# A change to a kernel

A Trainium2 kernel in raw Bass. Each change is traced through the code before it is run; then its result is given, and at the end why.

## The inputs

The reference program's inputs, by name, type and shape:

~~~text
x: float32 [32, 100, 256]
ctx_768: float32 [32, 361, 192]
L0_attn_mu_x: float32 [256]
L0_attn_W_x1: float32 [160, 256]
L0_attn_W_x2: float32 [256, 160]
L0_attn_x_bias: float32 [5, 256]
L0_attn_W_r: float32 [128, 256]
L0_attn_W_k: float32 [128, 256]
L0_attn_W_v: float32 [256, 256]
L0_attn_W_g: float32 [256, 256]
L0_attn_A_w: float32 [64, 256]
L0_attn_B_w: float32 [128, 64]
L0_attn_b_w: float32 [128]
L0_attn_bonus: float32 [4, 32]
L0_attn_gn_weight: float32 [256]
L0_attn_gn_bias: float32 [256]
L0_attn_W_o: float32 [256, 256]
L0_xattn_Wq: float32 [256, 256]
L0_xattn_bq: float32 [256]
L0_xattn_Wk: float32 [192, 256]
L0_xattn_bk: float32 [256]
L0_xattn_Wv: float32 [192, 256]
L0_xattn_bv: float32 [256]
L0_xattn_Wo: float32 [256, 256]
L0_xattn_bo: float32 [256]
L0_ffn_Wr: float32 [8, 256]
L0_ffn_W1: float32 [8, 1024, 256]
L0_ffn_W2: float32 [8, 256, 512]
~~~

## The kernel

This version passes the check below. Parts that the changes do not touch are left out, as marked.

~~~python
from contextlib import ExitStack
import concourse.bass as bass
from concourse import mybir
ALU = mybir.AluOpType
ACT = mybir.ActivationFunctionType
AX = mybir.AxisListType
F32 = mybir.dt.float32
BF16 = mybir.dt.bfloat16
U8 = mybir.dt.uint8
U32 = mybir.dt.uint32
I32 = mybir.dt.int32
BATCH, T, D = 32, 100, 256
EPS = 1e-5
G = 4
GROUPS = BATCH // G
GT = G * T
CC = D // 128
RH, RK, RV = 4, 32, 64
TP = 128
BRANCHES = 5
LEVELS = 8
S = 361
KC = 96
NH = 16
KEYS = (121, 120, 120)
KEY0 = (0, 121, 241)
WIDE = 128
Q_OVER = WIDE - 100
K_OVER = KEY0[2] + WIDE - S
CLAMP = 10000.0
E = 8
F = 512
FC = F // 128
EXPERT_TILES = BATCH * T // 128
TILES = (2 * BATCH * T + E * 127) // 128
CAP = BATCH * T
SPARE = TILES - 2 * BATCH * T // 128
SLOTS = E * CAP + SPARE * 128
# ... lines 39 to 44 stand in the diff
        eng.wait_ge(semaphore, count)
def stage_mixer(nc, w, x, x1, slot_rows, out, filled):
    with ExitStack() as ctx:
        def sb(name, shape, dt=F32):
            return ctx.enter_context(nc.sbuf_tensor(name, shape, dt))
        def sem(name):
            return ctx.enter_context(nc.semaphore(name))
# ... lines 52 to 68 left out
        ident = sb("ident", [T, T])
# ... lines 70 to 86 left out
        total = sb("total", [128, 2, G * TP // 2])
# ... lines 88 to 100 left out
        bank_l = [ctx.enter_context(nc.psum_tensor(f"bank_l{i}", [128, 512], F32)) for i in range(2)]
# ... lines 102 to 104 left out
        consts = sem("consts")
        waited = sem("waited")
# ... lines 107 to 151 left out
        gated = sem("gated")
# ... lines 153 to 161 left out
        CONSTS = 10
        LORA_BANK = (0, 1, 2, 3, 1, 2, 0, 1, 3, 0)
        COLS = (T, 50, 50, 48, 48, 48, 64, T - 64)
# ... lines 165 to 182 left out
        block = ctx.enter_context(nc.Block())
# ... lines 184 to 650 left out
            def weigh(g, p):
                pe.wait_ge(attn_done, (g + 1) * START[LEVELS])
                pe.wait_ge(val_done, (g + 1) * 2)
                after(pe, x1_done, 2 * g)
                for i in range(2):
                    for j in (2 * i, 2 * i + 1):
                        for h in range(RH):
                            mm = pe.matmul(bank_t[i][0:T, (j % 2) * D + h * RV:(j % 2) * D + (h + 1) * RV],
                                           attn[:, j, h, :], val[:, p, j, h * RV:(h + 1) * RV], start=True, stop=True)
                    mm.then_inc(o_summed, 1)
# ... lines 661 to 698 left out
def every_batch(body):
    for b in range(BATCH):
# ... lines 701 to 707 stand in the diff
        def sem(name):
            return ctx.enter_context(nc.semaphore(name))
# ... lines 710 to 719 left out
        power = sb("xpower", [T, 1])
# ... lines 721 to 727 stand in the diff
        xn = sb("xxn", [T, D])
# ... lines 729 to 731 left out
        q_part = sb("q_part", [128, 3, CC, T], BF16)
# ... lines 733 to 740 stand in the diff
        neg_diag = sb("neg_diag", [T, 2, 4, T], BF16)
        prob = sb("prob", [128, 2, 3, 4 * T])
        r_den = sb("r_den", [T, NH])
        ot = sb("ot", [128, 4 * T])
        heads = sb("heads", [T, D])
# ... lines 746 to 750 left out
        before = sb("before", [T, T])
        ones = sb("rones", [T, T])
        iota_e = sb("iota_e", [T, E])
        token = sb("token", [T, BATCH])
        iota_full = sb("iota_full", [1, EXPERT_TILES])
        iota_tile = sb("iota_tile", [1, TILES])
# ... lines 757 to 766 left out
        pairs = sb("pairs", [T, 2, E])
        earlier = sb("earlier", [T, 2, E])
# ... lines 769 to 771 left out
        n_rows = sb("n_rows", [1, E])
        n_tiles = sb("n_tiles", [1, E])
        end_tile = sb("end_tile", [1, E])
        skip = sb("skip", [1, E])
# ... lines 776 to 781 stand in the diff
        bank_o = ctx.enter_context(nc.psum_tensor("bank_o", [128, 512], F32))
        bank_m = ctx.enter_context(nc.psum_tensor("bank_m", [128, 512], F32))
        names = ("w_loaded consts waited sp_waited kv_loaded stats_done mv_done eps_added rstd_done xn_done "
                 "xn_turned xn_t_done q_summed q_done q_high q_rest q_mid q_low q_stacked "
                 "k_summed k_done k_high k_rest k_mid k_low k_stacked v_summed v_done "
                 "s_summed max_done neg_done diag_done st_summed clipped shifted exp_done pv_summed "
                 "ot_done back_turned den_done heads_done heads_turned heads_t_done out_summed bias_added "
# ... lines 789 to 795 stand in the diff
         k_summed, k_done, k_high, k_rest, k_mid, k_low, k_stacked, v_summed, v_done,
         s_summed, max_done, neg_done, diag_done, st_summed, clipped, shifted, exp_done, pv_summed,
         ot_done, back_turned, den_done, heads_done, heads_turned, heads_t_done, out_summed, bias_added,
# ... lines 799 to 815 stand in the diff
                if not isinstance(count, int) or count > 0:
                    sp.wait_ge(semaphore, count)
                    sp.sem_inc(sp_waited, 1)
            def load(b, p):
                until(kv_loaded, 16 * b)
                until(v_done, 3 * (b - 1))
                sp.dma_start(kv[:, p], w["ctx_t"][bass.ds(b, 1)].rearrange("o (c p) n -> p (o c) n", c=2)
                             ).then_inc(kv_loaded, 16)
# ... lines 824 to 834 stand in the diff
                until(k_high, CC * b + 1)
                keys((0, 2, 5), 0, 0)
                until(k_mid, CC * b + 1)
# ... lines 838 to 852 left out
            for tile, src in WEIGHTS:
                sp.dma_start(tile[:], src).then_inc(w_loaded, 16)
# ... lines 855 to 857 left out
            def keep(b):
                until(out_stored, 16 * b)
                until(x_done, b + 1)
                sp.dma_start(out[bass.ds(b * T, T), :], x1[:, b, :] if isinstance(b, int) else
                             x1[:, bass.ds(b, 1), :].rearrange("p o d -> p (o d)")).then_inc(out_stored, 16)
# ... lines 863 to 868 stand in the diff
                if more_than(b, 2):
# ... lines 870 to 874 left out
                if p == 1:
                    n = 2 * i + q // 2
                    sp.dma_start(w1[:, bass.ds(n, 1), :], w["w1"][:, bass.ds(n, 1), :]).then_inc(w1_loaded, 16)
                    if not (isinstance(b, int) and b < 4):
                        load_w2(n - 2)
# ... lines 880 to 901 stand in the diff
            pool.tensor_scalar(b_q4[:], b_q[:], 0.25, None, ALU.mult).then_inc(consts, 1)
            pool.wait_ge(consts, CONSTS)
            def norm(b):
                pool.wait_ge(mv_done, b + 1)
                after(pool, xn_done, b)
                pool.tensor_tensor(rstd[:, 0:1], mean_var[:, 1:2], eps[:], ALU.add).then_inc(eps_added, 1)
# ... lines 908 to 991 left out
            def body(b, q, i):
# ... lines 993 to 1022 left out
                if sends:
                    send(h, hp, 1, 1)
# ... lines 1025 to 1030 stand in the diff
            for j in range(2):
# ... lines 1032 to 1044 stand in the diff
            def keys(b, c):
# ... lines 1046 to 1048 left out
                act.activation(kf[:, c], bank_m[:, 0:S], ACT.Identity, bias=b_k[:, c:c + 1]).then_inc(k_done, 1)
            def keys_high(b, c):
# ... lines 1051 to 1053 left out
                act.activation(k_part[:, 0, c], kf[:, c], ACT.Copy).then_inc(k_high, 1)
# ... lines 1055 to 1082 left out
            def values(b, p, c):
                act.wait_ge(v_summed, 3 * b + max(c + 1, 2))
                act.activation(val[0:KEYS[c], p, c, 0:17 * NH].rearrange("p (h d) -> p h d", d=17)[:, :, 0:16],
                               bank_v[0:KEYS[c], (c % 2) * D:(c % 2 + 1) * D].rearrange("p (h d) -> p h d", d=16),
                               ACT.Copy).then_inc(v_done, 1)
# ... lines 1088 to 1123 left out
            def body(b, q, i):
                first = isinstance(b, int) and b == 0
                routed = not (isinstance(b, int) and b < 2)
                for t in range(4):
# ... lines 1128 to 1149 left out
                    if more_than(b, 2) and t == 2:
                        turned(b + 2)
                    if more_than(b, 2) and t == 3:
                        queries(b + 2)
# ... lines 1154 to 1167 stand in the diff
            def stream(b):
                return x1[:, b, :] if isinstance(b, int) else x1[:, bass.ds(b, 1), :].rearrange("p o d -> p (o d)")
            def moments(b):
# ... lines 1171 to 1173 left out
                dve.sem_inc(waited, 1)
# ... lines 1175 to 1224 left out
            def place(h, hp):
                dve.wait_ge(counted, h + 1)
                dve.wait_ge(hot_done, h + 1)
                dve.sem_inc(waited, 1)
                dve.tensor_tensor(chosen[:], one_hot[:], bank_m[0:T, 0:2 * E].rearrange("p (j e) -> p j e", j=2
                                  ).unsqueeze(2).to_broadcast([T, 2, 2, E]), ALU.mult).then_inc(chosen_done, 1)
                dve.wait_ge(chosen_done, h + 1)
                dve.tensor_reduce(slot_f[:], chosen[:], AX.X, ALU.add).then_inc(slot_f_done, 1)
# ... lines 1233 to 1261 stand in the diff
                dve.tensor_tensor(stream(b), resid[:, p], bank_m[0:T, 0:D], ALU.add).then_inc(x_done, 1)
# ... lines 1263 to 1268 left out
            def body(b, q, i):
                p, more = q % 2, more_than(b, 1)
                for t in range(4):
# ... lines 1272 to 1289 left out
                    if t == 2 and p == 1 and b >= 3:
# ... lines 1291 to 1307 stand in the diff
            pe.wait_ge(consts, CONSTS)
# ... lines 1309 to 1317 left out
            def turn(b):
                pe.wait_ge(xn_done, b + 1)
                after(pe, v_done, 3 * b)
                for c in range(CC):
                    mm = pe.transpose(bank_v[:, c * T:(c + 1) * T], xn[:, c * 128:(c + 1) * 128], ident[0:T, 0:T])
                mm.then_inc(xn_turned, 1)
# ... lines 1324 to 1330 left out
            def values(b, p, c):
                if c == 0:
                    pe.wait_ge(q_done, CC * (b + 1))
                if c == 2:
                    pe.wait_ge(v_done, 3 * b + 2)
                for i in range(2):
                    mm = pe.matmul(bank_v[0:KEYS[c], (c % 2) * D:(c % 2 + 1) * D],
                                   kv[:, p, i, KEY0[c]:KEY0[c] + KEYS[c]], w_v[:, i], start=(i == 0), stop=(i == 1))
                mm.then_inc(v_summed, 1)
            def scores(b, r, t, pair):
# ... lines 1341 to 1343 left out
                    pe.wait_ge(q_stacked, Q_STACKED * (b + 1))
# ... lines 1345 to 1360 stand in the diff
                if c == 0:
# ... lines 1362 to 1366 left out
            def weigh(b, p, t):
# ... lines 1368 to 1376 left out
            def back_turn(b, reader, count):
                pe.wait_ge(ot_done, b + 1)
                pe.wait_ge(reader, count)
                for t in range(4):
                    mm = pe.transpose(bank_m[0:T, t * 128:(t + 1) * 128], ot[:, t * T:(t + 1) * T], ident[:])
                mm.then_inc(back_turned, 1)
            def out_turn(b):
                pe.wait_ge(heads_done, b + 1)
                for c in range(CC):
                    mm = pe.transpose(bank_m[:, c * T:(c + 1) * T], heads[:, c * 128:(c + 1) * 128], ident[0:T, 0:T])
                mm.then_inc(heads_turned, 1)
            def out_project(b):
                pe.wait_ge(heads_t_done, CC * (b + 1))
                for c in range(CC):
                    mm = pe.matmul(bank_m[0:T, 0:D], heads_t[:, c], w_o[:, c], start=(c == 0), stop=(c == CC - 1))
                mm.then_inc(out_summed, 1)
            def turn3(b, q, reader, count, bank=bank_m):
                pe.wait_ge(xn3_done, b + 1)
                pe.wait_ge(reader, count)
                for c in range(CC):
                    mm = pe.transpose(bank[:, c * T:(c + 1) * T], row[:, q // 2, q % 2, 0, c * 128:(c + 1) * 128],
                                      ident[0:T, 0:T])
                mm.then_inc(xn3_turned, 1)
            def route(b, bank=bank_m):
                pe.wait_ge(xn3_t_done, b + 1)
                for c in range(CC):
                    mm = pe.matmul(bank[0:T, 0:E], xn3_t[:, c], w_router[:, c], start=(c == 0), stop=(c == CC - 1))
                mm.then_inc(l_summed, 1)
            def count(h, reader, n):
                pe.wait_ge(earlier_done, h + 1)
                pe.wait_ge(reader, n)
                pe.matmul(bank_m[0:T, 0:2 * E], before[:], pairs[:].rearrange("p j e -> p (j e)"), start=True,
# ... lines 1409 to 1418 stand in the diff
                keys(b, b, 1)
# ... lines 1420 to 1425 left out
            def body(b, q, i):
# ... lines 1427 to 1429 left out
                for t in range(4):
# ... lines 1431 to 1468 left out
                    if t == 1 and not first:
                        out_project(b - 1)
                    if more2 and t == 2:
# ... lines 1472 to 1652 stand in the diff
            return ctx.enter_context(nc.sbuf_tensor(name, shape, dt))
        shared = sb("residual", [128, BATCH, D])
        x1, w2 = shared[0:T], shared[:]
        ident = sb("xident", [128, 128])
        tile_expert = sb("tile_expert", [1, TILES], I32)
        tile_row = sb("tile_row", [1, TILES], I32)
        slot_rows = nc.dram_tensor("slot_rows", (SLOTS, ROW), F32, kind="Internal").ap()
        filled = ctx.enter_context(nc.semaphore("filled"))
        out_stored = ctx.enter_context(nc.semaphore("out_stored"))
        w1_loaded = ctx.enter_context(nc.semaphore("w1_loaded"))
# ... lines 1663 to 1671 stand in the diff
def padded(a, rows, cols):
# ... lines 1673 to 1680 left out
        half = 1 << (lv - 1)
# ... lines 1682 to 1692 left out
        rows = (b % 4) * lr
# ... lines 1694 to 1722 left out
        "iota_tile": np.arange(TILES, dtype=np.float32)[None, :],
# ... lines 1724 to 1738 left out
    result = run_bass_kernel_spmd(nc, [{f"in_{n}": a for n, a in arrays.items()}], core_ids=[0])
    return result.results[0]["out"][:BATCH * T].reshape(BATCH, T, D)
~~~

## The check

Each version is built for the chip and then run in the instruction-level simulator with its race detector on. The run must end, and the outputs must be finite and agree with the reference within bounds. A version can fail by a data race, a semaphore race, a deadlock, NaN or inf, wrong values, a read of memory that it has not written, or a refusal by the build. The simulator fills memory that was never written with NaN and refuses most reads of bytes that still belong to an earlier tile. The race detector takes semaphore waits and drains, with what follows from them, as order. Queue order serves between TensorE's matmuls and transposes, except in the row-tile case below; on another engine it does not order a compute instruction's write after an earlier compute instruction's read, whatever the distance. It also counts as data races, when nothing orders them, two engines on one PSUM bank and 32-partition quadrant, reads included; two matmuls from different row tiles of one tiling mode into one bank and quadrant; and two Pool instructions in which different Q7 cores both read or both write the same 16 partitions, the cores being counted from each operand's start partition. A wait on an engine's compute instruction covers its earlier compute instructions. Most reads of SBUF or PSUM bytes last written under another tensor's name are refused, padding included.

## Change 1, to the kernel above

~~~diff
--- before.py
+++ after.py
@@ -39,6 +39,8 @@
 FILLS = 9
 ROW = D + 2
 PADS = 128
+FIRST = 12
+assert 2 * (BATCH * T - 4 * T) // 2 - 7 * 127 >= 128 * FIRST
 assert CAP % 128 == 0 and SLOTS % (128 * FILLS) == 0 and 2 * E == BATCH // 2
 def after(eng, semaphore, count):
     if not isinstance(count, int) or count > 0:
@@ -701,7 +703,8 @@
         body(b, b % 4, b // 4)
 def more_than(b, n):
     return not isinstance(b, int) or b + n < BATCH
-def stage_attention(nc, w, x1, w1, w1_loaded, w2, w2_loaded, ident, slot_rows, out, out_stored, tile_expert, tile_row):
+def stage_attention_experts(nc, w, x1, w1, w1_loaded, w2, w2_loaded, ident, slot_rows, out, out_stored, tile_expert,
+                            tile_row):
     with ExitStack() as ctx:
         def sb(name, shape, dt=F32):
             return ctx.enter_context(nc.sbuf_tensor(name, shape, dt))
@@ -721,7 +724,6 @@
         eps = sb("xeps", [T, 1])
         w_router = sb("w_router", [128, CC, E])
         b_q4 = sb("xb_q4", [128, CC])
-        kv = sb("kv", [KC, 2, 2, S])
         stats = sb("xstats", [T, 6])
         mean_var = sb("xmean_var", [T, 2])
         rstd = sb("xrstd", [T, 2])
@@ -733,8 +735,6 @@
         kf = sb("kf", [128, CC, S])
         kr = sb("kr", [128, CC, S])
         k_part = sb("k_part", [128, 3, CC, S], BF16)
-        q_st = sb("q_st", [96, 3, NH * T + Q_OVER], BF16)
-        k_st = sb("k_st", [96, 3, NH * S + K_OVER], BF16)
         val = sb("xval", [128, 2, 3, 17 * NH + 15])
         neg_raw = sb("neg_raw", [T, NH])
         neg_max = sb("neg_max", [T, NH], BF16)
@@ -776,6 +776,29 @@
         past = sb("past", [1, TILES, E])
         expert_f = sb("expert_f", [1, TILES])
         row_f = sb("row_f", [1, TILES])
+        used = sb("used", [1, E])
+        used_rows = sb("used_rows", [1, E + 1])
+        cap_used = sb("cap_used", [1, E])
+        row_base = sb("row_base", [1, TILES])
+        q_st, k_st = [None] * 3, [None] * 3
+        q_st[1] = sb("q_st1", [96, NH * T + Q_OVER], BF16)
+        k_st[1] = sb("k_st1", [96, NH * S + K_OVER], BF16)
+        with ExitStack() as dead:
+            for place in (2, 0):
+                k_st[place] = dead.enter_context(nc.sbuf_tensor(f"k_st{place}", [96, NH * S + K_OVER], BF16))
+                q_st[place] = dead.enter_context(nc.sbuf_tensor(f"q_st{place}", [96, NH * T + Q_OVER], BF16))
+            kv = dead.enter_context(nc.sbuf_tensor("kv", [KC, 2, 2, S], F32))
+        U = 3
+        R = 6
+        rows = sb("rows", [128, R, ROW])
+        target = sb("target", [128, R], I32)
+        rows_t = sb("rows_t", [128, U, CC, 128])
+        silu = sb("silu", [128, U, F])
+        hidden = sb("hidden", [128, U, F])
+        hidden_t = sb("hidden_t", [128, U, FC, 128])
+        result = sb("result", [128, U, D])
+        w1_of = w1.rearrange("p (e c) f -> p e c f", c=CC)
+        w2_of = w2.rearrange("p (e f) d -> p e f d", f=FC)
         bank_s = ctx.enter_context(nc.psum_tensor("bank_s", [128, 2, 512], F32))
         bank_st = ctx.enter_context(nc.psum_tensor("bank_st", [128, 3, 512], F32))
         bank_v = ctx.enter_context(nc.psum_tensor("bank_v", [128, 512], F32))
@@ -789,7 +812,9 @@
                  "x_done stats3_done mv3_done eps3_added rstd3_done xn3_done xn3_turned xn3_t_done l_summed "
                  "offset_done offset3_done top_done index_done index_f_done gap_done gap_exp_done den_done3 first_done hot_done pairs_done "
                  "earlier_done earlier_next counted chosen_done slot_f_done slots_done row_copied token_done "
-                 "weight0_done weights_done scattered0 scattered1 totalled pool_waited step")
+                 "weight0_done weights_done scattered0 scattered1 totalled pool_waited step "
+                 "loaded turned rows_t_done summed silu_done hidden_done h_turned hidden_t_done y_summed result_done "
+                 "added target_done pe_waited")
         sems = {n: sem("x_" + n) for n in names.split()}
         (w_loaded, consts, waited, sp_waited, kv_loaded, stats_done, mv_done, eps_added, rstd_done, xn_done,
          xn_turned, xn_t_done, q_summed, q_done, q_high, q_rest, q_mid, q_low, q_stacked,
@@ -799,17 +824,30 @@
          x_done, stats3_done, mv3_done, eps3_added, rstd3_done, xn3_done, xn3_turned, xn3_t_done, l_summed,
          offset_done, offset3_done, top_done, index_done, index_f_done, gap_done, gap_exp_done, den_done3, first_done, hot_done, pairs_done,
          earlier_done, earlier_next, counted, chosen_done, slot_f_done, slots_done, row_copied, token_done,
-         weight0_done, weights_done, scattered0, scattered1, totalled, pool_waited, step) = sems.values()
+         weight0_done, weights_done, scattered0, scattered1, totalled, pool_waited, step,
+         loaded, turned, rows_t_done, summed, silu_done, hidden_done, h_turned, hidden_t_done, y_summed, result_done,
+         added, target_done, pe_waited) = sems.values()
         WEIGHTS = [(w_q, w["xq"]), (w_k, w["xk"]), (w_v, w["xv"]), (w_o, w["xo"]), (b_q, w["xbq"]),
                    (b_k, w["xbk"]), (b_v, w["xbv"]), (b_o, w["xbo"]), (ident, w["ident128"]),
                    (w_router, w["router"]), (before, w["before"]), (iota_e, w["iota_e"]), (token, w["token"]),
                    (iota_full, w["iota_full"]), (iota_tile, w["iota_tile"])]
-        CONSTS = 12
+        CONSTS = 17
+        FIRST_MAP = 14
+        ALL_MAP = FIRST_MAP + 4 + 6 + 4 + 4
         SENT = 4 * 16
         scattered = (scattered0, scattered1)
         Q_STACKED = 6 * 16
         K_STACKED = 6 * CC * 16
+        ebank_v = (bank_st[:, 0], bank_st[:, 1])
+        ebank_g = (bank_st[:, 2], bank_s[:, 0])
+        ebank_x, ebank_y, ebank_h = bank_s[:, 1], bank_v, bank_o
         block = ctx.enter_context(nc.Block())
+        def later_tiles(eng, body):
+            with eng.Fori(FIRST // R, TILES // R) as k:
+                for i in range(R):
+                    body(R * k + i, i % R, i % 2)
+            for i in range(TILES - TILES % R, TILES):
+                body(i, i % R, i % 2)
         @block.sync
         def _(sp):
             def until(semaphore, count):
@@ -824,11 +862,11 @@
             def stack(b, r):
                 def queries(slots, parts):
                     for slot in slots:
-                        heads = q_st[16 * slot:16 * slot + 16, r, 0:NH * T].rearrange("p (h n) -> p h n", h=8)
+                        heads = q_st[r][16 * slot:16 * slot + 16, 0:NH * T].rearrange("p (h n) -> p h n", h=8)
                         sp.dma_start(heads, q_part[:, parts].rearrange("p c n -> p (c n)")).then_inc(q_stacked, 16)
                 def keys(slots, parts, c):
                     for slot in slots:
-                        heads = k_st[16 * slot:16 * slot + 16, r, 0:NH * S].rearrange("p (h c n) -> p h c n", h=8, c=CC)
+                        heads = k_st[r][16 * slot:16 * slot + 16, 0:NH * S].rearrange("p (h c n) -> p h c n", h=8, c=CC)
                         sp.dma_start(heads[:, :, c], k_part[:, parts, c]).then_inc(k_stacked, 16)
                 until(st_summed, 12 * (b - 2))
                 until(s_summed, 8 * (b - 2))
@@ -863,6 +901,7 @@
             def load_w2(n):
                 until(out_stored, 32 * (n + 1))
                 until(xn3_done, 2 * (n + 1))
+                until(w2_loaded, 16 * n)
                 sp.dma_start(w2[:, bass.ds(2 * n, 2), :], w["w2"][:, bass.ds(2 * n, 2), :]).then_inc(w2_loaded, 16)
             def body(b, q, i):
                 p = q % 2
@@ -880,22 +919,40 @@
             every_batch(body)
             keep(BATCH - 2)
             load_w2(BATCH // 2 - 2)
+            def row_tile(i, r):
+                at = sp.value_load(tile_row[0:1, bass.ds(i, 1)], min_val=0, max_val=SLOTS - 128)
+                until(result_done, i - R + 1)
+                until(loaded, 16 * i)
+                sp.dma_start(rows[:, r], slot_rows[bass.ds(at, 128), :]).then_inc(loaded, 16)
+            until(step, FIRST_MAP)
+            for hp in range(2):
+                until(scattered[hp], SENT * (BATCH // 4 - 1))
+            for i in range(R):
+                row_tile(i, i)
             keep(BATCH - 1)
             load_w2(BATCH // 2 - 1)
+            for i in range(R, FIRST):
+                row_tile(i, i % R)
+            until(step, ALL_MAP)
+            for hp in range(2):
+                until(scattered[hp], SENT * BATCH // 4)
+            later_tiles(sp, lambda i, r, bank: row_tile(i, r))
             until(out_stored, 16 * BATCH)
         @block.gpsimd
         def _(pool):
             pool.memset(power[:], -0.5).then_inc(consts, 1)
             pool.memset(eps[:], EPS).then_inc(consts, 1)
             pool.memset(ones_b[:], 1.0).then_inc(consts, 1)
-            pool.memset(q_st[:, :, NH * T:], 0.0).then_inc(consts, 1)
-            pool.memset(k_st[:, :, NH * S:], 0.0).then_inc(consts, 1)
+            for place in range(3):
+                pool.memset(q_st[place][:, NH * T:], 0.0).then_inc(consts, 1)
+                pool.memset(k_st[place][:, NH * S:], 0.0).then_inc(consts, 1)
             pool.memset(val[:], 0.0).then_inc(consts, 1)
             pool.wait_ge(w_loaded, 16 * len(WEIGHTS))
             pool.memset(ones[:], 1.0).then_inc(consts, 1)
             pool.memset(minus[:], -1.0).then_inc(consts, 1)
             pool.memset(earlier[:], 0.0).then_inc(consts, 1)
-            pool.wait_ge(consts, 9)
+            pool.memset(used_rows[:], 0.0).then_inc(consts, 1)
+            pool.wait_ge(consts, CONSTS - 3)
             pool.memset(val[:, :, :, 0:17 * NH].rearrange("p a c (h d) -> p (a c) h d", d=17)[:, :, :, 16:17],
                         1.0).then_inc(consts, 1)
             pool.tensor_copy(ident_b[:], ident[0:T, 0:T]).then_inc(consts, 1)
@@ -1025,6 +1082,14 @@
                 if more_than(b, 1):
                     diag(b + 1, 0)
             every_batch(body)
+            def add(i, r):
+                pool.wait_ge(target_done, i + 1)
+                pool.wait_ge(result_done, i + 1)
+                after(pool, added, 16 * i)
+                pool.sem_inc(pool_waited, 1)
+                pool.indirect_dma_start(
+                    out=out, out_offset=bass.IndirectOffsetOnAxis(ap=target[:, r:r + 1], axis=0),
+                    in_=result[:, r % U], in_offset=None, compute_op=ALU.add).then_inc(added, 16)
             last = BATCH // 2 - 1
             tag(last - 1, 0)
             count_on(last - 1)
@@ -1032,13 +1097,19 @@
                 for c in range(2):
                     send(last - 1, 0, j, c)
             norm3(BATCH - 1)
+            pool.wait_ge(out_stored, 16 * (BATCH - 1))
+            add(0, 0)
+            add(1, 1)
             route_pair(last)
             tag(last, 1)
             for j in range(2):
                 for c in range(2):
                     send(last, 1, j, c)
-            for hp in range(2):
-                pool.wait_ge(scattered[hp], SENT * (last + 1) // 2)
+            pool.wait_ge(out_stored, 16 * BATCH)
+            for i in range(2, FIRST):
+                add(i, i % R)
+            later_tiles(pool, lambda i, r, bank: add(i, r))
+            pool.wait_ge(added, 16 * TILES)
         @block.scalar
         def _(act):
             act.wait_ge(consts, CONSTS)
@@ -1154,14 +1225,37 @@
                     if more_than(b, 2) and t >= 2:
                         keys_high(b + 2, t - 2)
             every_batch(body)
+            def silus(i, u, bank):
+                act.wait_ge(summed, 2 * i + 1)
+                after(act, hidden_done, i - 2)
+                act.activation(silu[:, u], ebank_g[bank], ACT.Silu).then_inc(silu_done, 1)
+            def hidden_turn(i, u):
+                act.wait_ge(h_turned, i + 1)
+                after(act, y_summed, i - 2)
+                act.activation(hidden_t[:, u], ebank_h[:].rearrange("p (f n) -> p f n", f=FC),
+                               ACT.Copy).then_inc(hidden_t_done, 1)
+            def expert_tile(i, r, bank):
+                silus(i, r % U, bank)
+                hidden_turn(i, r % U)
             out_copy(BATCH - 1)
             turned3(BATCH - 2, bank_v)
             second_row(BATCH - 2, 2)
+            silus(0, 0, 0)
+            hidden_turn(0, 0)
             heads_turn(BATCH - 1)
+            silus(1, 1, 1)
+            hidden_turn(1, 1)
             norm3(BATCH - 1, 3, BATCH // 4 - 1)
+            silus(2, 2, 0)
             turned3(BATCH - 1)
             second_row(BATCH - 1, 3)
+            hidden_turn(2, 2)
+            silus(3, 0, 1)
             gap_exps(BATCH // 2 - 1)
+            hidden_turn(3, 0)
+            for i in range(4, FIRST):
+                expert_tile(i, i % R, i % 2)
+            later_tiles(act, expert_tile)
         @block.vector
         def _(dve):
             dve.wait_ge(consts, CONSTS)
@@ -1233,29 +1327,67 @@
                 dve.wait_ge(slot_f_done, h + 1)
                 dve.wait_ge(first_done, h + 1)
                 dve.tensor_tensor(slots[:, hp], slot_f[:], first_slot[:], ALU.add).then_inc(slots_done, 1)
-            def tile_map():
-                count = [0]
-                def then(ins):
-                    count[0] += 1
-                    ins.then_inc(step, 1)
-                    dve.wait_ge(step, count[0])
-                needs = past[:].rearrange("p i e -> p (i e)")[:, 0:E * EXPERT_TILES].rearrange("p (e i) -> p e i", e=E)
+            steps = [0]
+            def then(ins):
+                steps[0] += 1
+                ins.then_inc(step, 1)
+                dve.wait_ge(step, steps[0])
+            def needs(n):
+                return past[:].rearrange("p i e -> p (i e)")[:, 0:n * EXPERT_TILES].rearrange("p (e i) -> p e i", e=n)
+            def first_map():
+                seen = E - 1
+                over = past[:, 0:FIRST, 0:seen]
                 dve.wait_ge(totalled, 1)
-                then(dve.tensor_copy(n_rows[:], bank_v[0:1, 0:E]))
-                then(dve.tensor_tensor(needs, n_rows[:].unsqueeze(2).to_broadcast([1, E, EXPERT_TILES]),
+                then(dve.tensor_scalar(n_rows[:], bank_m[0:1, 256:256 + E], -127.0, None, ALU.add))
+                then(dve.tensor_tensor(needs(seen), n_rows[:, 0:seen].unsqueeze(2).to_broadcast([1, seen, EXPERT_TILES]),
+                                       iota_full[:].unsqueeze(1).to_broadcast([1, seen, EXPERT_TILES]), ALU.is_gt))
+                then(dve.tensor_reduce(n_tiles[:, 0:seen], needs(seen), AX.X, ALU.add))
+                then(dve.tensor_tensor_scan(end_tile[:, 0:seen], ones[0:1, 0:seen], n_tiles[:, 0:seen], 0.0, ALU.mult,
+                                            ALU.add))
+                then(dve.tensor_scalar(skip[:, 0:seen], n_tiles[:, 0:seen], -128.0, float(CAP), ALU.mult, ALU.add))
+                then(dve.tensor_tensor(over, iota_tile[:, 0:FIRST].unsqueeze(2).to_broadcast([1, FIRST, seen]),
+                                       end_tile[:, 0:seen].unsqueeze(1).to_broadcast([1, FIRST, seen]), ALU.is_ge))
+                then(dve.tensor_reduce(expert_f[:, 0:FIRST], over, AX.X, ALU.add))
+                then(dve.tensor_copy(tile_expert[:, 0:FIRST], expert_f[:, 0:FIRST]))
+                then(dve.tensor_tensor(over, over, skip[:, 0:seen].unsqueeze(1).to_broadcast([1, FIRST, seen]),
+                                       ALU.mult))
+                then(dve.tensor_reduce(row_f[:, 0:FIRST], over, AX.X, ALU.add))
+                then(dve.scalar_tensor_tensor(row_f[:, 0:FIRST], iota_tile[:, 0:FIRST], 128.0, row_f[:, 0:FIRST],
+                                              ALU.mult, ALU.add))
+                then(dve.tensor_copy(tile_row[:, 0:FIRST], row_f[:, 0:FIRST]))
+                then(dve.tensor_tensor(used[:, 0:seen], end_tile[:, 0:seen], n_tiles[:, 0:seen], ALU.subtract))
+                then(dve.tensor_scalar(end_tile[:, 0:seen], end_tile[:, 0:seen], float(FIRST), None, ALU.min))
+                assert steps[0] == FIRST_MAP
+            def used_map():
+                seen = E - 1
+                then(dve.scalar_tensor_tensor(used[:, 0:seen], used[:, 0:seen], float(FIRST), end_tile[:, 0:seen],
+                                              ALU.min, ALU.subtract))
+                then(dve.tensor_scalar(used_rows[:, 0:seen], used[:, 0:seen], -128.0, None, ALU.mult))
+                then(dve.tensor_scalar(cap_used[:], used_rows[:, 1:E + 1], float(CAP), None, ALU.add))
+                then(dve.tensor_scalar(row_base[:], iota_tile[:], 128.0, used_rows[:, 0:1], ALU.mult, ALU.add))
+            rest = past[:, 0:TILES - FIRST]
+            late = slice(0, TILES - FIRST)
+            def rest_ends():
+                dve.wait_ge(totalled, 2)
+                then(dve.tensor_copy(n_rows[:], bank_m[0:1, 256:256 + E]))
+                then(dve.tensor_tensor(needs(E), n_rows[:].unsqueeze(2).to_broadcast([1, E, EXPERT_TILES]),
                                        iota_full[:].unsqueeze(1).to_broadcast([1, E, EXPERT_TILES]), ALU.is_gt))
-                then(dve.tensor_reduce(n_tiles[:], needs, AX.X, ALU.add))
+                then(dve.tensor_reduce(n_tiles[:], needs(E), AX.X, ALU.add))
+                then(dve.scalar_tensor_tensor(skip[:], n_tiles[:], -128.0, cap_used[:], ALU.mult, ALU.add))
+                then(dve.scalar_tensor_tensor(n_tiles[:], used_rows[:, 0:E], -1.0 / 128, n_tiles[:], ALU.mult, ALU.add))
                 then(dve.tensor_tensor_scan(end_tile[:], ones[0:1, 0:E], n_tiles[:], 0.0, ALU.mult, ALU.add))
-                then(dve.tensor_scalar(skip[:], n_tiles[:], -128.0, float(CAP), ALU.mult, ALU.add))
-                then(dve.tensor_tensor(past[:], iota_tile[:].unsqueeze(2).to_broadcast([1, TILES, E]),
-                                       end_tile[:].unsqueeze(1).to_broadcast([1, TILES, E]), ALU.is_ge))
-                then(dve.tensor_reduce(expert_f[:], past[:], AX.X, ALU.add))
-                then(dve.tensor_scalar(expert_f[:], expert_f[:], float(E - 1), None, ALU.min))
-                then(dve.tensor_copy(tile_expert[:], expert_f[:]))
-                then(dve.tensor_tensor(past[:], past[:], skip[:].unsqueeze(1).to_broadcast([1, TILES, E]), ALU.mult))
-                then(dve.tensor_reduce(row_f[:], past[:], AX.X, ALU.add))
-                then(dve.scalar_tensor_tensor(row_f[:], iota_tile[:], 128.0, row_f[:], ALU.mult, ALU.add))
-                then(dve.tensor_copy(tile_row[:], row_f[:]))
+            def rest_experts():
+                then(dve.tensor_tensor(rest, iota_tile[:, late].unsqueeze(2).to_broadcast([1, TILES - FIRST, E]),
+                                       end_tile[:].unsqueeze(1).to_broadcast([1, TILES - FIRST, E]), ALU.is_ge))
+                then(dve.tensor_reduce(expert_f[:, late], rest, AX.X, ALU.add))
+                then(dve.tensor_scalar(expert_f[:, late], expert_f[:, late], float(E - 1), None, ALU.min))
+                then(dve.tensor_copy(tile_expert[:, FIRST:TILES], expert_f[:, late]))
+            def rest_rows():
+                then(dve.tensor_tensor(rest, rest, skip[:].unsqueeze(1).to_broadcast([1, TILES - FIRST, E]), ALU.mult))
+                then(dve.tensor_reduce(row_f[:, late], rest, AX.X, ALU.add))
+                then(dve.tensor_tensor(row_f[:, late], row_base[:, late], row_f[:, late], ALU.add))
+                then(dve.tensor_copy(tile_row[:, FIRST:TILES], row_f[:, late]))
+                assert steps[0] == ALL_MAP
             def residual(b, p):
                 dve.wait_ge(out_summed, b + 1)
                 dve.wait_ge(bias_added, b + 1)
@@ -1291,17 +1423,68 @@
                         one_hots(2 * i - 1 + q // 2)
                     if t == 3 and more_than(b, 3):
                         moments(b + 3)
+                    if t == 2 and not more:
+                        first_map()
+                    if t == 3 and not more:
+                        used_map()
             every_batch(body)
+            def rows_turn(i, r):
+                dve.wait_ge(turned, i + 1)
+                after(dve, summed, 2 * (i - 2))
+                dve.tensor_copy(rows_t[:, r % U], ebank_x[:, 0:CC * 128].rearrange("p (c n) -> p c n", c=CC)
+                                ).then_inc(rows_t_done, 1)
+                dve.wait_ge(loaded, 16 * (i + 1))
+                after(dve, added, 16 * (i - R + 1))
+                dve.tensor_copy(target[:, r:r + 1], rows[:, r, D + 1:D + 2]).then_inc(target_done, 1)
+            def gated(i, u, bank):
+                dve.wait_ge(summed, 2 * i + 2)
+                dve.wait_ge(silu_done, i + 1)
+                after(dve, h_turned, i - 2)
+                dve.tensor_tensor(hidden[:, u], silu[:, u], ebank_v[bank], ALU.mult).then_inc(hidden_done, 1)
+            def result_out(i, r):
+                dve.wait_ge(y_summed, i + 1)
+                after(dve, added, 16 * (i - 2))
+                dve.tensor_scalar(result[:, r % U], ebank_y[:, 0:D], rows[:, r, D:D + 1], None,
+                                  ALU.mult).then_inc(result_done, 1)
+            def expert_tile(i, r, bank):
+                gated(i, r % U, bank)
+                if not (isinstance(i, int) and i == TILES - 1):
+                    rows_turn(i + 1, (r + 1) % R)
+                result_out(i - 1, (r - 1) % R)
             last = BATCH // 2 - 1
+            rows_turn(0, 0)
             place(last - 1, 0)
+            gated(0, 0, 0)
             normalise(BATCH - 1)
             best_two(BATCH - 2, 0, last, bank_v)
+            rows_turn(1, 1)
+            gated(1, 1, 1)
             residual(BATCH - 1, (BATCH - 1) % 2)
             moments3(BATCH - 1)
+            rows_turn(2, 2)
+            result_out(0, 0)
+            gated(2, 2, 0)
+            rows_turn(3, 3)
+            result_out(1, 1)
             best_two(BATCH - 1, 1, last)
             one_hots(last)
+            gated(3, 0, 1)
             place(last, 1)
-            tile_map()
+            rest_ends()
+            rows_turn(4, 4)
+            result_out(2, 2)
+            gated(4, 1, 0)
+            rest_experts()
+            rows_turn(5, 5)
+            result_out(3, 3)
+            gated(5, 2, 1)
+            rest_rows()
+            rows_turn(6, 0)
+            result_out(4, 4)
+            for i in range(6, FIRST):
+                expert_tile(i, i % R, i % 2)
+            later_tiles(dve, expert_tile)
+            result_out(TILES - 1, (TILES - 1) % R)
         @block.tensor
         def _(pe):
             pe.wait_ge(w_loaded, 16 * len(WEIGHTS))
@@ -1345,16 +1528,16 @@
                 after(pe, max_done, 2 * n + pair)
                 for i in range(2):
                     h = 4 * t + 2 * pair + i
-                    mm = pe.matmul(bank_s[0:WIDE, i, 0:S], q_st[:, r, h * T:h * T + WIDE],
-                                   k_st[:, r, h * S:(h + 1) * S], start=True, stop=True)
+                    mm = pe.matmul(bank_s[0:WIDE, i, 0:S], q_st[r][:, h * T:h * T + WIDE],
+                                   k_st[r][:, h * S:(h + 1) * S], start=True, stop=True)
                 mm.then_inc(s_summed, 1)
             def scores_t(n, r, t, c):
                 after(pe, exp_done, 3 * (n - 1) + c + 1)
                 for j in range(4):
                     h = 4 * t + j
                     at = h * S + KEY0[c]
-                    mm = pe.matmul(bank_st[0:WIDE, c, j * T:(j + 1) * T], k_st[:, r, at:at + WIDE],
-                                   q_st[:, r, h * T:(h + 1) * T], start=(j == 0),
+                    mm = pe.matmul(bank_st[0:WIDE, c, j * T:(j + 1) * T], k_st[r][:, at:at + WIDE],
+                                   q_st[r][:, h * T:(h + 1) * T], start=(j == 0),
                                    stop=False, skip_group_check=True)
                 mm.then_inc(st_summed, 1)
             def shift(n, t, c):
@@ -1409,10 +1592,11 @@
                           stop=False)
                 pe.matmul(bank_m[0:T, 0:2 * E], ones[:], earlier[:].rearrange("p j e -> p (j e)"), start=False,
                           stop=True).then_inc(counted, 1)
-            def total():
-                pe.wait_ge(index_done, BATCH - 1)
-                pe.matmul(bank_v[0:1, 0:E], ones[:, 0:1], earlier[:, 1], start=True, stop=False)
-                pe.matmul(bank_v[0:1, 0:E], ones[:, 0:1], pairs[:, 1], start=False, stop=True).then_inc(totalled, 1)
+            def total_before(counts):
+                pe.matmul(bank_m[0:1, 256:256 + E], ones[:, 0:1], counts, start=True, stop=True).then_inc(totalled, 1)
+            def total(first, second):
+                pe.matmul(bank_m[0:1, 256:256 + E], ones[:, 0:1], first, start=True, stop=False)
+                pe.matmul(bank_m[0:1, 256:256 + E], ones[:, 0:1], second, start=False, stop=True).then_inc(totalled, 1)
             for b in (0, 1):
                 keys(b, b, 0)
                 turn(b)
@@ -1472,181 +1656,88 @@
                         turn(b + 2)
                     if more2 and t == 3:
                         queries(b + 2)
+                    if not more and t == 1:
+                        pe.wait_ge(earlier_next, BATCH // 2 - 2)
+                        total_before(earlier[:, 0])
             every_batch(body)
-            last = BATCH // 2 - 1
-            count(last - 1, x_done, BATCH - 1)
-            weigh(BATCH - 1, (BATCH - 1) % 2, 3)
-            turn3(BATCH - 2, 2, v_done, 3 * BATCH, bank_v)
-            back_turn(BATCH - 1, chosen_done, last)
-            route(BATCH - 2, bank_v)
-            out_turn(BATCH - 1)
-            out_project(BATCH - 1)
-            turn3(BATCH - 1, 3, x_done, BATCH)
-            route(BATCH - 1)
-            count(last, index_done, BATCH)
-            total()
-def stage_experts(nc, w1, w1_loaded, w2, w2_loaded, ident, tile_expert, tile_row, slot_rows, out):
-    with ExitStack() as ctx:
-        def sb(name, shape, dt=F32):
-            return ctx.enter_context(nc.sbuf_tensor(name, shape, dt))
-        def sem(name):
-            return ctx.enter_context(nc.semaphore("e_" + name))
-        U = 3
-        R = 6
-        rows = sb("rows", [128, R, ROW])
-        target = sb("target", [128, R], I32)
-        rows_t = sb("rows_t", [128, U, CC, 128])
-        silu = sb("silu", [128, U, F])
-        hidden = sb("hidden", [128, U, F])
-        hidden_t = sb("hidden_t", [128, U, FC, 128])
-        result = sb("result", [128, U, D])
-        bank_x = ctx.enter_context(nc.psum_tensor("ebank_x", [128, 512], F32))
-        bank_v = [ctx.enter_context(nc.psum_tensor(f"ebank_v{i}", [128, 512], F32)) for i in range(2)]
-        bank_g = [ctx.enter_context(nc.psum_tensor(f"ebank_g{i}", [128, 512], F32)) for i in range(2)]
-        bank_h = ctx.enter_context(nc.psum_tensor("ebank_h", [128, 512], F32))
-        bank_y = ctx.enter_context(nc.psum_tensor("ebank_y", [128, 512], F32))
-        loaded = sem("loaded")
-        turned = sem("turned")
-        rows_t_done = sem("rows_t_done")
-        summed = sem("summed")
-        silu_done = sem("silu_done")
-        hidden_done = sem("hidden_done")
-        h_turned = sem("h_turned")
-        hidden_t_done = sem("hidden_t_done")
-        y_summed = sem("y_summed")
-        result_done = sem("result_done")
-        added = sem("added")
-        target_done = sem("target_done")
-        waited = sem("waited")
-        pe_waited = sem("pe_waited")
-        pool_waited = sem("pool_waited")
-        w1_of = w1.rearrange("p (e c) f -> p e c f", c=CC)
-        w2_of = w2.rearrange("p (e f) d -> p e f d", f=FC)
-        block = ctx.enter_context(nc.Block())
-        def every_tile(eng, body):
-            for i in range(R):
-                body(i, i % R, i % 2)
-            with eng.Fori(1, TILES // R) as k:
-                for i in range(R):
-                    body(R * k + i, i % R, i % 2)
-            for i in range(TILES - TILES % R, TILES):
-                body(i, i % R, i % 2)
-        @block.sync
-        def _(sp):
-            def until(semaphore, count):
-                if not isinstance(count, int) or count > 0:
-                    sp.wait_ge(semaphore, count)
-                    sp.sem_inc(waited, 1)
-            def body(i, r, bank):
-                at = sp.value_load(tile_row[0:1, bass.ds(i, 1)], min_val=0, max_val=SLOTS - 128)
-                until(result_done, i - R + 1)
-                until(loaded, 16 * i)
-                sp.dma_start(rows[:, r], slot_rows[bass.ds(at, 128), :]).then_inc(loaded, 16)
-            every_tile(sp, body)
-        @block.tensor
-        def _(pe):
-            pe.wait_ge(w1_loaded, 16 * 2 * E)
-            pe.wait_ge(w2_loaded, 16 * 2 * E)
-            def first(i, r):
+            def rows_turn(i, r):
                 pe.wait_ge(loaded, 16 * (i + 1))
                 after(pe, rows_t_done, i)
                 for c in range(CC):
-                    mm = pe.transpose(bank_x[:, c * 128:(c + 1) * 128], rows[:, r, c * 128:(c + 1) * 128], ident[:])
+                    mm = pe.transpose(ebank_x[:, c * 128:(c + 1) * 128], rows[:, r, c * 128:(c + 1) * 128], ident[:])
                 mm.then_inc(turned, 1)
             def up(i, u, bank):
                 expert = pe.value_load(tile_expert[0:1, bass.ds(i, 1)], min_val=0, max_val=E - 1)
                 after(pe, hidden_done, i - 1)
                 pe.wait_ge(rows_t_done, i + 1)
                 pe.sem_inc(pe_waited, 1)
-                for half, dst in ((1, bank_g[bank]), (0, bank_v[bank])):
+                for half, dst in ((1, ebank_g[bank]), (0, ebank_v[bank])):
                     for c in range(CC):
-                        mm = pe.matmul(dst[:], rows_t[:, u, c], w1_of[:, bass.ds(expert, 1), c, half * F:(half + 1) * F
-                                                                      ].rearrange("p o f -> p (o f)"),
+                        mm = pe.matmul(dst, rows_t[:, u, c], w1_of[:, bass.ds(expert, 1), c, half * F:(half + 1) * F
+                                                                   ].rearrange("p o f -> p (o f)"),
                                        start=(c == 0), stop=(c == CC - 1))
                     mm.then_inc(summed, 1)
-                return expert
-            def down(i, u, expert):
+            def down(i, u):
                 pe.wait_ge(hidden_done, i + 1)
                 after(pe, hidden_t_done, i)
                 for f in range(FC):
-                    mm = pe.transpose(bank_h[:, f * 128:(f + 1) * 128], hidden[:, u, f * 128:(f + 1) * 128], ident[:])
+                    mm = pe.transpose(ebank_h[:, f * 128:(f + 1) * 128], hidden[:, u, f * 128:(f + 1) * 128], ident[:])
                 mm.then_inc(h_turned, 1)
-            def out(i, u):
+            def expert_out(i, u):
                 expert = pe.value_load(tile_expert[0:1, bass.ds(i, 1)], min_val=0, max_val=E - 1)
                 after(pe, result_done, i)
                 pe.wait_ge(hidden_t_done, i + 1)
                 pe.sem_inc(pe_waited, 1)
                 for f in range(FC):
-                    mm = pe.matmul(bank_y[:, 0:D], hidden_t[:, u, f], w2_of[:, bass.ds(expert, 1), f].rearrange("p o d -> p (o d)"),
+                    mm = pe.matmul(ebank_y[:, 0:D], hidden_t[:, u, f],
+                                   w2_of[:, bass.ds(expert, 1), f].rearrange("p o d -> p (o d)"),
                                    start=(f == 0), stop=(f == FC - 1))
                 mm.then_inc(y_summed, 1)
-            def body(i, r, bank):
-                u = r % U
-                first_tile = isinstance(i, int) and i == 0
-                if first_tile:
-                    first(0, 0)
-                up(i, u, bank)
+            def expert_tile(i, r, bank):
+                up(i, r % U, bank)
                 if not (isinstance(i, int) and i == TILES - 1):
-                    first(i + 1, (r + 1) % R)
-                if not first_tile:
-                    out(i - 1, (u + 2) % U)
-                down(i, u, None)
-            every_tile(pe, body)
-            out(TILES - 1, (TILES - 1) % U)
-        @block.scalar
-        def _(act):
-            def body(i, r, bank):
-                u = r % U
-                act.wait_ge(summed, 2 * i + 1)
-                after(act, hidden_done, i - 2)
-                act.activation(silu[:, u], bank_g[bank][:], ACT.Silu).then_inc(silu_done, 1)
-                act.wait_ge(h_turned, i + 1)
-                after(act, y_summed, i - 2)
-                act.activation(hidden_t[:, u], bank_h[:].rearrange("p (f n) -> p f n", f=FC),
-                               ACT.Copy).then_inc(hidden_t_done, 1)
-            every_tile(act, body)
-        @block.vector
-        def _(dve):
-            def turn(i, r):
-                dve.wait_ge(turned, i + 1)
-                after(dve, summed, 2 * (i - 2))
-                dve.tensor_copy(rows_t[:, r % U], bank_x[:, 0:CC * 128].rearrange("p (c n) -> p c n", c=CC)
-                                ).then_inc(rows_t_done, 1)
-                dve.wait_ge(loaded, 16 * (i + 1))
-                after(dve, added, 16 * (i - R + 1))
-                dve.tensor_copy(target[:, r:r + 1], rows[:, r, D + 1:D + 2]).then_inc(target_done, 1)
-            def result_out(i, r):
-                dve.wait_ge(y_summed, i + 1)
-                after(dve, added, 16 * (i - 2))
-                dve.tensor_scalar(result[:, r % U], bank_y[:, 0:D], rows[:, r, D:D + 1], None,
-                                  ALU.mult).then_inc(result_done, 1)
-            def body(i, r, bank):
-                u = r % U
-                first_tile = isinstance(i, int) and i == 0
-                if first_tile:
-                    turn(0, 0)
-                dve.wait_ge(summed, 2 * i + 2)
-                dve.wait_ge(silu_done, i + 1)
-                after(dve, h_turned, i - 2)
-                dve.tensor_tensor(hidden[:, u], silu[:, u], bank_v[bank][:], ALU.mult).then_inc(hidden_done, 1)
-                if not (isinstance(i, int) and i == TILES - 1):
-                    turn(i + 1, (r + 1) % R)
-                if not first_tile:
-                    result_out(i - 1, (r - 1) % R)
-            every_tile(dve, body)
-            result_out(TILES - 1, (TILES - 1) % R)
-        @block.gpsimd
-        def _(pool):
-            def body(i, r, bank):
-                pool.wait_ge(target_done, i + 1)
-                pool.wait_ge(result_done, i + 1)
-                after(pool, added, 16 * i)
-                pool.sem_inc(pool_waited, 1)
-                pool.indirect_dma_start(
-                    out=out, out_offset=bass.IndirectOffsetOnAxis(ap=target[:, r:r + 1], axis=0),
-                    in_=result[:, r % U], in_offset=None, compute_op=ALU.add).then_inc(added, 16)
-            every_tile(pool, body)
-            pool.wait_ge(added, 16 * TILES)
+                    rows_turn(i + 1, (r + 1) % R)
+                expert_out(i - 1, (r + U - 1) % U)
+                down(i, r % U)
+            last = BATCH // 2 - 1
+            pe.wait_ge(max_done, 2 * 4 * BATCH)
+            rows_turn(0, 0)
+            pe.wait_ge(step, FIRST_MAP)
+            pe.wait_ge(w1_loaded, 16 * 2 * E)
+            weigh(BATCH - 1, (BATCH - 1) % 2, 3)
+            turn3(BATCH - 2, 2, v_done, 3 * BATCH, bank_v)
+            count(last - 1, x_done, BATCH - 1)
+            up(0, 0, 0)
+            back_turn(BATCH - 1, chosen_done, last)
+            route(BATCH - 2, bank_v)
+            rows_turn(1, 1)
+            down(0, 0)
+            out_turn(BATCH - 1)
+            up(1, 1, 1)
+            out_project(BATCH - 1)
+            rows_turn(2, 2)
+            pe.wait_ge(index_done, BATCH - 1)
+            pe.wait_ge(w2_loaded, 16 * (2 * E - 1))
+            expert_out(0, 0)
+            down(1, 1)
+            up(2, 2, 0)
+            turn3(BATCH - 1, 3, x_done, BATCH)
+            rows_turn(3, 3)
+            expert_out(1, 1)
+            route(BATCH - 1)
+            down(2, 2)
+            up(3, 0, 1)
+            count(last, index_done, BATCH)
+            total(earlier[:, 1], pairs[:, 1])
+            rows_turn(4, 4)
+            expert_out(2, 2)
+            down(3, 0)
+            for i in range(4, FIRST):
+                expert_tile(i, i % R, i % 2)
+            pe.wait_ge(step, ALL_MAP)
+            pe.wait_ge(w2_loaded, 16 * 2 * E)
+            later_tiles(pe, expert_tile)
+            expert_out(TILES - 1, (TILES - 1) % U)
 def decoder_layer(nc, w, out):
     with ExitStack() as ctx:
         def sb(name, shape, dt=F32):
@@ -1663,9 +1754,8 @@
         w2_loaded = ctx.enter_context(nc.semaphore("w2_loaded"))
         stage_mixer(nc, w, w["x"], x1, slot_rows, out, filled)
         w1 = sb("expert_w1", [128, E * CC, 2 * F])[:]
-        stage_attention(nc, w, x1, w1, w1_loaded, w2, w2_loaded, ident, slot_rows, out, out_stored, tile_expert,
-                        tile_row)
-        stage_experts(nc, w1, w1_loaded, w2, w2_loaded, ident, tile_expert, tile_row, slot_rows, out)
+        stage_attention_experts(nc, w, x1, w1, w1_loaded, w2, w2_loaded, ident, slot_rows, out, out_stored, tile_expert,
+                                tile_row)
 def blocks(a):
     import numpy as np
     return np.ascontiguousarray(a.reshape(-1, 128, a.shape[-1]).transpose(1, 0, 2))
~~~

### Trace

1. The diff, hunk by hunk.
- Constants: `FIRST = 12` and an assert.
- `stage_attention` is renamed; `kv`, `q_st` and `k_st` leave their old allocation.
- New SBUF: `used`, `used_rows`, `cap_used`, `row_base`, `q_st1`, `k_st1`. A closed scope `dead` holds `k_st2`, `q_st2`, `k_st0`, `q_st0`, `kv`. The expert tiles `rows` to `result` are allocated after it.
- Thirteen semaphores are added; `CONSTS` goes 12 to 17; `FIRST_MAP = 14`, `ALL_MAP = 32`. Expert banks alias `bank_st`, `bank_s`, `bank_v`, `bank_o`.
- SP: `stack` indexes lists; `load_w2` gains `until(w2_loaded, 16 * n)`; `row_tile` loads join the tail.
- Pool: six pad memsets, `used_rows`, and `add`.
- ACT: `silus` and `hidden_turn` interleave with the tail.
- DVE: `tile_map` splits into five maps; `rows_turn`, `gated`, `result_out` arrive.
- PE: totals move to `bank_m[0:1, 256:264]`; expert steps interleave; `stage_experts` is removed.

2. Constants. The assert reads 2·2800//2 − 889 = 1911 ≥ 1536 and holds. `TILES` = (6400 + 1016)//128 = 57; `Fori(2, 9)` covers tiles 12..53 and the tail 54..56. Pool increments of `consts`: 3 + 6 + 1 + 3 + 1 = 14 = `CONSTS - 3`, then three more give 17. `first_map` has 14 steps; 4 + 6 + 4 + 4 more give 32.

3. Names. Do new names shadow old ones? `turned` is now a semaphore of the function, while the ACT body calls `turned(b + 2)`; that helper's definition is left out, and a definition inside the ACT block would win there. DVE and PE use the semaphore. `for place in` rebinds only an outer or Pool-local name; DVE defines its own `place`.

4. Placement. Per partition `k_st` holds (5776 + 8)·2 = 11568 B, `q_st` (1600 + 28)·2 = 3256 B, `kv` 5776 B. If the freed range is reused from its start, ignoring padding: `k_st2` 0..11568, `q_st2` ..14824, `k_st0` ..26392, `q_st0` ..29648, `kv` ..35424. New tiles: `rows` 0..6192, `target` ..6216, `rows_t` ..9288, `silu` ..15432, `hidden` ..21576, `hidden_t` ..27720, `result` ..30792. They fit, so SBUF does not grow. Only place 1 is kept apart, which fits r = b % 3 with batch 31 on place 1; the line that computes r is left out. Then batch 29 last uses place 2 and batch 30 place 0.

5. Overlaid writes against the last stack reads. `rows` loads wait `step ≥ 14`. `first_map` waits `totalled ≥ 1`, incremented by `total_before` on PE at batch 31, t = 1, which comes after the matmuls of batches 29 and 30 on place 2 and place 0. `rows_t`, `silu`, `hidden` and `result` are written after `turned`, `summed` or `y_summed`, later still on PE. Each tile is read only in slices written under its own name: `rows[:, r]` whole by the DMA, `rows_t[:, u]` 256 elements, `target[:, r]`. Closed by those waits.

6. `w2_loaded`. Printed loads: p = 1, b ≥ 5 gives n = b//2 = 2..15, so `load_w2(0..13)`, then 14 and 15. That is 16 loads, total 256 = `16 * 2 * E`. The new `until(w2_loaded, 16 * n)` makes 240 mean exactly loads 0..14. Load n writes blocks 2n, 2n+1; load 15 writes 30, 31, part of expert 7 (28..31). Early tiles take their expert from a sum over `seen = 7` ends, and the assert keeps twelve tiles inside experts 0..6, so blocks ≤ 27. Closed by `pe.wait_ge(w2_loaded, 16 * (2 * E - 1))`.

7. Early rows. `total_before(earlier[:, 0])` follows `earlier_next ≥ 14`. `n_rows − 127 > iota_full` counts full tiles if `iota_full` holds multiples of 128; its values are left out. SP waits `scattered[hp] ≥ 64·7`, that is 14 pairs. Later sends write rows past the counted ones. Late tiles wait 64·8. DVE reads of `bank_m` in `first_map` precede PE's `count(14)` through `pe.wait_ge(step, FIRST_MAP)`; PE's earlier `bank_m` work in batch 31 lies in lines left out.

8. Expert banks against attention. PE `rows_turn(0)` writes `bank_s[:, 1]` after `max_done ≥ 256`, the last maxima. `up(0)` writes `bank_st[:, 2]` and `bank_st[:, 0]` after `weigh(31, 1, 3)`, whose waits are left out. `down(0)` writes `bank_o` after `back_turn(31)` waited `ot_done ≥ 32`. `expert_out(0)` writes `bank_v` after `index_done ≥ 31` and after `route(30)` waited `xn3_t_done`. Those close.

9. `bank_m` in the tail. PE order: `count(14)`, `back_turn(31)` after `chosen_done ≥ 15`, `out_turn` after `heads_done`, `out_project`, `turn3(31)` after `x_done ≥ 32`, `route(31)`, then
`count(last, index_done, BATCH)` ending in `.then_inc(counted, 1)`, directly followed by
`total(earlier[:, 1], pairs[:, 1])`, two matmuls into `bank_m[0:1, 256:264]`.
DVE runs `place(last, 1)`: `wait_ge(counted, 16)`, `wait_ge(hot_done, 16)`, then reads `bank_m[0:T, 0:16]`. Question: what orders that read against the writes of `total`? `counted` reaches 16 at the second matmul of `count`, before `total`. DVE waits `totalled ≥ 2` only in `rest_ends`, after `place`. `total` contains no wait, and the old `pe.wait_ge(index_done, BATCH - 1)` went with the old version, which wrote `bank_v`, another bank. `chosen_done ≥ 16` is not awaited by PE between the two calls. Partition 0 lies in quadrant 0, which the read of partitions 0..99 also touches. The Trainium skill, "PSUM — Partial Sum Buffer", states that two engines on one bank and quadrant collide even at disjoint columns. No semaphore chain links the two accesses in either direction, so the conflict exists on every schedule.

10. Deadlock walk of the tail. DVE `gated(0)` needs `up(0)`, which needs `rows_turn(0)` on DVE and follows `count(14)`. `back_turn` needs `place(14)`, which stands before `gated(0)`. ACT `hidden_turn(0)` needs `down(0)`, which needs `gated(0)` and `rows_t_done ≥ 1`; it stands before `heads_turn(31)` and PE's `out_turn`. `loaded` for tiles 0..5 issues before `keep(31)`. Pool `add(0)`, `add(1)` need `result_out(0)`, `result_out(1)`, which DVE issues before `best_two(31)`. `result_out(3)` needs `added ≥ 16`; `rows_turn(6, 0)` needs `result_done ≥ 1` on SP. No cycle appears in the printed lines.

11. `out` in DRAM. `add(0)` and `add(1)` follow `out_stored ≥ 16·31` while `keep(31)` may be in flight. Their targets are tokens of batches ≤ 27, away from rows 3100..3199. A race here is possible only if the detector takes the whole of `out`; `keep(31)` follows `x_done ≥ 32`.

12. Weighing. The build asserts and counts agree, the overlay is ordered, and no cycle shows. The unordered pair of step 9, PE `total` against DVE `place(last, 1)` on `bank_m` quadrant 0, is certain and ranks first. A possible race on `out`, or on `bank_m` around `total_before`, would be of the same kind. A build refusal or an earlier foreign-name read from unseen placement ranks below. The version is expected to fail by a PSUM bank conflict.

Verdict before the run: it fails with a data race (chance of passing: 10 in 100).

### Result

The version failed with a data race.

~~~text
PsumBankConflict: PSUM bank conflict (core 0): DVE READ(bank_m) and the earlier PE WRITE(bank_m) both use PSUM bank 7, partitions 0-31, and nothing orders them: the earlier instruction is PE instruction #5679 and engine DVE is only synchronized with PE instructions through #5678.
Prior Instruction I-20758 :  PE Matmult wait:S[x_earlier_next]>=14 out=[dt.float32@bank_m_set+256:[[512, 1], [1, 8]]] in=[dt.float32@earlier_set:[[16, 100], [1, 8]], dt.float32@rones_set:[[100, 100], [1, 1]]] start_tensor_calc=True stop_tensor_calc=True tile_size=(128, 32) tile_position=(0, 0)  update:S[x_totalled]++1
Current Instruction I-13823 : DVE TensorTensor wait:S[x_bias_added]>=31 out=[dt.float32@residual_set+7680:[[8192, 100], [1, 256]]] in=[dt.float32@resid_set:[[512, 100], [1, 256]], dt.float32@bank_m_set:[[512, 100], [1, 256]]] op=AluOpType.add  update:S[x_x_done]++1
~~~

## Trying a fix

The message pairs PE #5679, the added `total_before(earlier[:, 0])`, writing `bank_m[0:1, 256:264]`, with the DVE add in `residual(30, ...)`, reading `bank_m[0:T, 0:D]` under its `bias_added` wait for 31. `out_project(30)` comes just before in the printed PE order, so `out_summed` releases that read while the total, waiting only for `earlier_next`, writes the same bank and quadrant 0. PE must first wait for `x_done` 31. DVE's synchronization at the read ends at #5678, so nothing it awaited depends on the total, and the new wait closes no cycle. Reordering would rest on left-out lines. Step 9 found the same slip later: `total` follows `count(last, ...)` while `place(last, 1)` reads `bank_m`; there PE needs `chosen_done` 16, incremented by the reading instruction.

~~~diff
--- before.py
+++ after.py
@@ -1659,4 +1659,5 @@
                     if not more and t == 1:
                         pe.wait_ge(earlier_next, BATCH // 2 - 2)
+                        pe.wait_ge(x_done, BATCH - 1)
                         total_before(earlier[:, 0])
             every_batch(body)
@@ -1729,4 +1730,5 @@
             up(3, 0, 1)
             count(last, index_done, BATCH)
+            pe.wait_ge(chosen_done, BATCH // 2)
             total(earlier[:, 1], pairs[:, 1])
             rows_turn(4, 4)
~~~

Each wait counts the very DVE read that conflicts, so both totals follow their readers. DVE reaches `residual(30, ...)` before the `totalled` wait of `first_map`, and `place(last, 1)` before that of `rest_ends`; the printed predecessors of the second need no PE work after `total`. No semaphore or space is added. The remaining risk is a fault hidden until now, in the overlaid SBUF, the early rows or `out`; it is moderate because much code is left out. Chance of passing: 76 in 100.

The patched version passed the check.

The run confirms that both hunks together pass; neither was run alone, so the second is not proven needed, and the patched version was not run on a chip. The patch cures the fault. PE gives up running ahead of the two DVE reads. "PE must first wait for `x_done` 31" is too strong: a total issued before the matmul that raises `out_summed` would be ordered with that read too.

## Why change 1 failed

The rule comes from the Trainium skill, "PSUM — Partial Sum Buffer": two engines on one bank and quadrant need a semaphore, whatever the columns. Before the change `total()` wrote `bank_v`, and `count(last - 1, x_done, BATCH - 1)` waited for the residual's read. The change issues `total_before` into `bank_m` ahead of that wait.

On a chip (not run), an overlap in time raises `PSUM_COLLISION` and can give the reader wrong data.

The trace in hindsight. The outcome was reached through a different pair: step 9 decided it with `total` against `place(last, 1)`. That gap stands in the code and the wait for `chosen_done` closes it, but the failing run stopped earlier and never showed it.

Step 7 is false in "PE's earlier `bank_m` work in batch 31 lies in lines left out": `out_project(b - 1)` at `t == 1` and the read in `residual` are printed. Step 12 is false in its order: the step 9 pair "ranks first", yet the conflict around `total_before`, called "possible", came first.

Step 4's "so SBUF does not grow" holds for the overlaid tiles alone: `used`, `used_rows`, `cap_used` and `row_base` are added space.

Steps 3, 4, 5, 7 and 8 rested on left-out lines. The patched version keeps the overlay, `turned` and `add(0)`, `add(1)`, so the checker accepts them.

To carry over. When a PE write is moved into spare columns of a PSUM bank that is already in use, find the accesses of other engines to the same bank and 32-partition quadrant. Each must be ordered before or after the new write, at every place where it is inserted. For a read that waits on the increment of a PE matmul or transpose, the new write may come before that instruction (if it ends an accumulation group, before the group's first matmul), or after a wait that covers the read, directly or through a chain.
